# A change to a kernel

A Trainium2 kernel in Tile for eight cores. Each change is traced through the code before it is run; then its result is given, and at the end why.

## The inputs

From the reference program:

~~~python
kernel_name = 'mk_decoder_postln_d1_seqx_r8_f8f59e'
~~~

The reference program's inputs, by name, type and shape, before any split over the cores:

~~~text
x: bfloat16 [16, 100, 128]
ctx_1024: bfloat16 [16, 1444, 128]
fside_Bx16_0: bfloat16 [16, 16]
L0_attn_g_norm: bfloat16 [128]
L0_attn_w_qkv: bfloat16 [128, 384]
L0_attn_b_qkv: bfloat16 [384]
L0_attn_w_proj: bfloat16 [128, 128]
L0_attn_b_proj: bfloat16 [128]
L0_xattn_ln1_w: bfloat16 [128]
L0_xattn_ln1_b: bfloat16 [128]
L0_xattn_ln2_w: bfloat16 [128]
L0_xattn_ln2_b: bfloat16 [128]
L0_xattn_Wq: bfloat16 [128, 1024]
L0_xattn_Wkv: bfloat16 [128, 2048]
L0_xattn_Wout: bfloat16 [1024, 128]
L0_ffn_w_q: bfloat16 [128, 2048]
L0_ffn_bn_gamma: bfloat16 [2048]
L0_ffn_bn_beta: bfloat16 [2048]
L0_ffn_keys: bfloat16 [8, 32, 2, 128]
L0_ffn_down_embed: bfloat16 [1024, 128]
L0_ffn_up_embed: bfloat16 [1024, 128]
~~~

## The kernel

This version passes the check below.

~~~python
import ml_dtypes
import numpy as np
import concourse.bass as bass
from concourse import mybir
F = mybir.ActivationFunctionType
A = mybir.AluOpType
X = mybir.AxisListType.X
f32 = mybir.dt.float32
bf = mybir.dt.bfloat16
SH = ("core_a", "core_b", "hbm")
B, S, D, H, DH, C = 2, 100, 128, 16, 64, 1444
NC = 12
CR = [128] * 11 + [36]
BIG = 2.0 ** 60
LN3 = 1.0986122886681098
NT = B * S
NU = 13
NP = NU * 16
def input_shard_spec():
    return {
        "x": (SH, None, None),
        "ctx_1024": (SH, None, None),
        "fside_Bx16_0": (SH, None),
    }
def _consts():
    half = D // 2
    inv = (1.0 / np.power(np.float32(10000.0), np.arange(half, dtype=np.float32) / np.float32(half))).astype(np.float32)
    ang = (np.arange(S, dtype=np.float32)[:, None] * inv[None]).astype(np.float64)
    c = np.round(np.cos(ang)).T
    s = np.round(np.sin(ang)).T
    cosT = np.concatenate([c, c], 0)
    sinT = np.concatenate([-s, s], 0)
    ident = np.eye(D)
    c0 = np.eye(D)
    c0[0, :] = -1.0
    c0[0, 0] = 0.0
    pack = np.concatenate([ident, c0, cosT, cosT, sinT, sinT], 1).astype(ml_dtypes.bfloat16)
    k = np.arange(128)[:, None] % 64
    r2 = (k == np.arange(64)[None]).astype(np.float32)
    i = np.arange(1024)[None] // 32
    j = np.arange(1024)[None] % 32
    sel = (k == i).astype(np.float32) + (k == 32 + j).astype(np.float32)
    m = (np.arange(128)[:, None] % 16 == np.arange(16)[None]).astype(np.float32)
    pack2 = np.concatenate([r2, sel, m], 1).astype(ml_dtypes.bfloat16)
    return pack, pack2
def kernel(tc, ins, outs):
    nc = tc.nc
    V, G, AC, PE, SP = nc.vector, nc.gpsimd, nc.scalar, nc.tensor, nc.sync
    ins = {k: v[(slice(None),) * len(v.shape)] for k, v in ins.items()}
    out = outs[0][:, :, :]
    p1, p2 = _consts()
    cst = nc.inline_tensor(p1, name="cpack")
    cst2 = nc.inline_tensor(p2, name="cpack2")
    from contextlib import ExitStack
    with ExitStack() as es:
        cp = es.enter_context(tc.sbuf_pool(name="const", bufs=1))
        wk = es.enter_context(tc.sbuf_pool(name="work", bufs=2))
        ep = es.enter_context(tc.sbuf_pool(name="epool", bufs=4))
        psc = es.enter_context(tc.psum_pool(name="psc", bufs=2))
        pm = es.enter_context(tc.psum_pool(name="pm", bufs=2))
        es2 = ExitStack()
        pu = es2.enter_context(tc.psum_pool(name="pu", bufs=1))
        kept = {}
        def T(shape, dt, name):
            if name not in kept:
                kept[name] = cp.tile(shape, dt, name=name)
            return kept[name]
        def mm(o, l, r, start=True, stop=True, **k):
            return PE.matmul(o, lhsT=l, rhs=r, start=start, stop=stop, **k)
        AC.preload_act_table_set("natural_log_exp_and_others")
        xs = T([S, B, D], bf, "xs")
        SP.dma_start(out=xs[:], in_=ins["x"].rearrange("b s d -> s b d"))
        cpk = T([D, 656], bf, "cpk")
        SP.dma_start(out=cpk[:], in_=cst[:, :])
        ident, c0, rope = cpk[:, 0:128], cpk[:, 128:256], cpk[:, 256:656]
        wqkv = T([D, 384], bf, "wqkv")
        SP.dma_start(out=wqkv[:], in_=ins["L0_attn_w_qkv"])
        vr = T([37, D], bf, "vr")
        for i, n in enumerate(["L0_attn_g_norm", "L0_xattn_ln1_w", "L0_xattn_ln1_b", "L0_xattn_ln2_w", "L0_xattn_ln2_b"]):
            (AC if i < 3 else SP).dma_start(out=vr[i : i + 1, :], in_=ins[n].unsqueeze(0))
        ctxs = []
        def load_ctx(b):
            ct = T([128, NC, D], bf, f"ctx{b}")
            for lo, hi in ((0, 6), (6, 11)):
                SP.dma_start(out=ct[:, lo:hi, :], in_=ins["ctx_1024"][b, lo * 128 : hi * 128, :].rearrange("(c p) d -> p c d", p=128))
            SP.dma_start(out=ct[0:36, 11, :], in_=ins["ctx_1024"][b, 1408:1444, :])
            ctxs.append(ct)
        bqkv = T([128, 384], bf, "bqkv")
        V.memset(bqkv[:], 0.0)
        G.dma_start(out=bqkv[0:1, :], in_=ins["L0_attn_b_qkv"].unsqueeze(0))
        G.dma_start(out=vr[5:21, :], in_=ins["L0_ffn_bn_gamma"].rearrange("(r d) -> r d", d=D))
        G.dma_start(out=vr[21:37, :], in_=ins["L0_ffn_bn_beta"].rearrange("(r d) -> r d", d=D))
        load_ctx(0)
        wproj = T([D, D], bf, "wproj")
        SP.dma_start(out=wproj[:], in_=ins["L0_attn_w_proj"])
        bproj = T([S, D], bf, "bproj")
        G.dma_start(out=bproj[:], in_=ins["L0_attn_b_proj"].unsqueeze(0).broadcast_to([S, D]))
        fb = T([128, B * H], bf, "fb")
        G.dma_start(out=fb[:], in_=ins["fside_Bx16_0"].rearrange("b h -> (b h)").unsqueeze(0).broadcast_to([128, B * H]))
        wkv = T([D, 2048], bf, "wkv")
        SP.dma_start(out=wkv[:, 0:1024], in_=ins["L0_xattn_Wkv"][:, 0:1024])
        wq = T([D, 1024], bf, "wq")
        SP.dma_start(out=wq[:], in_=ins["L0_xattn_Wq"])
        SP.dma_start(out=wkv[:, 1024:2048], in_=ins["L0_xattn_Wkv"][:, 1024:2048])
        wout = T([D, 8, D], bf, "wout")
        SP.dma_start(out=wout[:], in_=ins["L0_xattn_Wout"].rearrange("(c p) d -> p c d", p=128))
        load_ctx(1)
        wfq = T([D, 2048], bf, "wfq")
        SP.dma_start(out=wfq[:], in_=ins["L0_ffn_w_q"])
        keys = T([D, 4, D], bf, "keys")
        SP.dma_start(out=keys[:], in_=ins["L0_ffn_keys"].rearrange("h k p d -> (h k p) d").rearrange("(c r) d -> r c d", r=128))
        cpk2 = T([D, 1104], bf, "cpk2")
        SP.dma_start(out=cpk2[:], in_=cst2[:, :])
        R2, SEL, SM = cpk2[:, 0:64], cpk2[:, 64:1088], cpk2[:, 1088:1104]
        down = T([D, 8, D], bf, "down")
        SP.dma_start(out=down[:], in_=ins["L0_ffn_down_embed"].rearrange("(c p) d -> p c d", p=128))
        up = T([D, 8, D], bf, "up")
        SP.dma_start(out=up[:], in_=ins["L0_ffn_up_embed"].rearrange("(c p) d -> p c d", p=128))
        SMx = T([128, 16, 32], bf, "SMx")
        epsA = T([128, 1], f32, "epsA")
        V.memset(epsA[:], 1e-6)
        epsL = T([128, 1], f32, "epsL")
        V.memset(epsL[:], 1e-5)
        epsQ = T([128, 1], f32, "epsQ")
        V.memset(epsQ[:], 1e-10)
        ones = T([128, S], bf, "ones")
        V.memset(ones[:], 1.0)
        def rstd(dst, src, eps, scale=1.0):
            t = wk.tile(list(src.shape), f32, name="lnv", tag="lnv")
            n = src.shape[0]
            AC.activation(t[:], src, F.Ln, bias=eps[0:n, :], scale=scale)
            AC.activation(dst, t[:], F.Exp, scale=-0.5)
        def stats(src, n):
            st = wk.tile([n, 6], f32, name="st6", tag="st6")
            mv = wk.tile([n, 2], f32, name="mv2", tag="mv2")
            V.bn_stats(st[:], src)
            V.bn_aggr(mv[:], st[:])
            return mv
        vp = psc.tile([128, 37], bf, name="vp", tag="sc")
        PE.transpose(vp[:], vr[:], ident[0:37, 0:37])
        vc = T([128, 37], f32, "vc")
        V.tensor_copy(vc[:], vp[:])
        gn, l1w, l1b, l2w, l2b = (vc[:, i : i + 1] for i in range(5))
        gam, bet = vc[:, 5:21], vc[:, 21:37]
        base = T([S, B, D], f32, "base")
        x1 = T([S, B, D], f32, "x1")
        lnT = T([128, B, S], bf, "lnT")
        asc = LN3 / float(np.sqrt(np.float32(D)))
        wsw = T([D, 2, D], bf, "wsw")
        bsw = T([128, 2, D], bf, "bsw")
        wv4, bv4 = wqkv[:, 0:256].rearrange("p (i k) -> p i k", i=2), bqkv[:, 0:256].rearrange("p (i k) -> p i k", i=2)
        for t in range(2):
            G.tensor_copy(bsw[:, :, t * 64 : t * 64 + 64], bv4[:, :, 64 - t * 64 : 128 - t * 64])
            G.tensor_copy(wsw[:, :, t * 64 : t * 64 + 64], wv4[:, :, 64 - t * 64 : 128 - t * 64])
        def self_attn(b):
            slots = [(pu, "u0"), (pu, "u1")] if b == 0 else [(pm, "m"), (pm, "m")]
            turn = [0]
            def pt(shape, dt, name):
                pool, tag = slots[turn[0] % 2]
                turn[0] += 1
                return pool.tile(shape, dt, name=name, tag=tag)
            ssq = wk.tile([S, 1], f32, name="ssq", tag="ssq")
            junk = wk.tile([S, D], f32, name="junk", tag="junk")
            xb = xs[:, b, :]
            V.scalar_tensor_tensor(junk[:], xb, 1.0, xb, A.mult, A.mult, accum_out=ssq[:])
            yield
            rs = wk.tile([S, 1], f32, name="rs", tag="rs")
            rstd(rs[:], ssq[:], epsA, 1.0 / D)
            yield
            dhi = wk.tile([S, S], bf, name="dhi", tag="dhi")
            dlo = wk.tile([S, S], bf, name="dlo", tag="dlo")
            V.tensor_scalar(dhi[:], ident[0:S, 0:S], rs[:], None, A.mult)
            V.scalar_tensor_tensor(dlo[:], ident[0:S, 0:S], rs[:], dhi[:], A.mult, A.subtract)
            yield
            hps = pt([128, S], f32, "hps")
            mm(hps[:], xb, dhi[:], True, False)
            mm(hps[:], xb, dlo[:], False, True)
            yield
            hh = wk.tile([128, S], bf, name="hh", tag="hh")
            hl = wk.tile([128, S], bf, name="hl", tag="hl")
            V.tensor_scalar(hh[:], hps[:], gn, None, A.mult)
            V.scalar_tensor_tensor(hl[:], hps[:], gn, hh[:], A.mult, A.subtract)
            yield
            qk = pt([128, 4, S], f32, "qk")
            for i in range(4):
                o = qk[:, i, :]
                w, wb = (wqkv[:, i * 128 : i * 128 + 128], bqkv[:, i * 128 : i * 128 + 128]) if i < 2 else (wsw[:, i - 2], bsw[:, i - 2])
                mm(o, wb, ones[:], i == 0, False, skip_group_check=True)
                mm(o, w, hh[:], False, False, skip_group_check=True)
                mm(o, w, hl[:], False, i == 3, skip_group_check=True)
            vps = pt([S, D], f32, "vps")
            mm(vps[:], ones[:], bqkv[:, 256:384], True, False)
            mm(vps[:], hh[:], wqkv[:, 256:384], False, False)
            mm(vps[:], hl[:], wqkv[:, 256:384], False, True)
            yield
            t1 = wk.tile([128, 4, S], f32, name="t1", tag="t1")
            qr = wk.tile([128, 2, S], f32, name="qr", tag="qr")
            V.tensor_tensor(t1[:], qk[:], rope.rearrange("p (i s) -> p i s", s=S), A.mult)
            V.tensor_tensor(qr[:], t1[:, 0:2], t1[:, 2:4], A.add)
            yield
            vsb = wk.tile([S, D], bf, name="vsb", tag="vsb")
            AC.copy(vsb[:], vps[:])
            sps = pt([S, S], f32, "sps")
            mm(sps[:], qr[:, 0, :], qr[:, 1, :])
            yield
            mx = wk.tile([S, 1], f32, name="mx", tag="mx")
            V.tensor_reduce(mx[:], sps[:], axis=X, op=A.max)
            nmx = wk.tile([S, 1], f32, name="nmx", tag="nmx")
            V.tensor_scalar(nmx[:], mx[:], -asc, None, A.mult)
            yield
            ee = wk.tile([S, S], bf, name="ee", tag="ee")
            esum = wk.tile([S, 1], f32, name="esum", tag="esum")
            AC.activation(ee[:], sps[:], F.Exp, bias=nmx[:], scale=asc, accum_out=esum[:])
            yield
            etp = pt([S, S], bf, "etp")
            PE.transpose(etp[:], ee[:], ident[0:S, 0:S])
            yield
            et = wk.tile([S, S], bf, name="et", tag="et")
            V.tensor_copy(et[:], etp[:])
            ers = wk.tile([S, 1], f32, name="ers", tag="ers")
            V.reciprocal(ers[:], esum[:])
            yield
            ops = pt([128, S], f32, "ops")
            mm(ops[:], vsb[:], et[:])
            yield
            oT = wk.tile([128, S], bf, name="oT", tag="oT")
            V.tensor_copy(oT[:], ops[:])
            yield
            yps = pt([S, D], f32, "yps")
            mm(yps[:], oT[:], wproj[:])
            yield
            G.tensor_tensor(base[:, b, :], xb, xb, A.add)
            G.tensor_tensor(base[:, b, :], base[:, b, :], bproj[:], A.add)
            pre = wk.tile([S, D], f32, name="pre", tag="pre")
            V.scalar_tensor_tensor(pre[:], yps[:], ers[:], base[:, b, :], A.mult, A.add)
            yield
            mv = stats(pre[:], S)
            yield
            r2 = wk.tile([S, 1], f32, name="r2", tag="r2")
            rstd(r2[:], mv[:, 1:2], epsQ, 1.0 + 1e-5)
            yield
            xh = wk.tile([S, D], bf, name="xh", tag="xh")
            V.tensor_scalar(xh[:], pre[:], mv[:, 0:1], r2[:], A.subtract, A.mult)
            yield
            ltp = pt([128, S], bf, "ltp")
            PE.transpose(ltp[:], xh[:], ident[0:S, 0:S])
            yield
            lnop[b] = V.tensor_scalar(lnT[:, b, :], ltp[:], l2w, l2b, A.mult, A.add)
            yield
            late.append((b, pre, mv))
        late, lnop = [], {}
        def after(i, j):
            tc.add_manual_dep(i.ins, j.ins.name, mybir.DependencyInfo(mybir.DependencyClass.NoSync, mybir.DependencyReason.DATA), reason="keep this order")
        def make_x1():
            b, pre, mv = late.pop(0)
            r1 = wk.tile([S, 1], f32, name="r1", tag="r1")
            rstd(r1[:], mv[:, 1:2], epsL)
            G.tensor_scalar(x1[:, b, :], pre[:], mv[:, 0:1], r1[:], A.subtract, A.mult)
        zs, zTs = [], []
        def ctx_norm(b):
            st = wk.tile([128, NC, 6], f32, name="cst6", tag="cst6")
            V.memset(st[:], 1.0)
            for c in range(NC):
                r = CR[c]
                i = V.bn_stats(st[0:r, c, :], ctxs[b][0:r, c, :])
                if b == 1:
                    after(i, lnop[0])
                yield
            mu = wk.tile([128, NC], f32, name="cmu", tag="cmu")
            dm = wk.tile([128, NC], f32, name="cdm", tag="cdm")
            m2 = wk.tile([128, NC], f32, name="cm2", tag="cm2")
            V.tensor_tensor(mu[:], st[:, :, 1], st[:, :, 4], A.add)
            V.tensor_tensor(dm[:], st[:, :, 1], st[:, :, 4], A.subtract)
            V.tensor_tensor(m2[:], st[:, :, 2], st[:, :, 5], A.add)
            yield
            V.scalar_tensor_tensor(dm[:], dm[:], 32.0, dm[:], A.mult, A.mult)
            V.tensor_scalar(mu[:], mu[:], 0.5, None, A.mult)
            V.tensor_tensor(m2[:], m2[:], dm[:], A.add)
            rc = wk.tile([128, NC], f32, name="rc", tag="rc")
            yield
            rstd(rc[:], m2[:], epsL, 1.0 / D)
            yield
            nm = wk.tile([128, NC], f32, name="cnm", tag="cnm")
            V.scalar_tensor_tensor(nm[:], mu[:], -1.0, rc[:], A.mult, A.mult)
            z = T([128, NC, D], bf, f"z{b}")
            zT = T([128, NC, D], bf, f"zT{b}")
            G.memset(z[:, 11, :], 0.0)
            G.memset(zT[:, 11, :], 0.0)
            def apply(eng, cc):
                r = CR[cc]
                eng.tensor_scalar(z[0:r, cc, :], ctxs[b][0:r, cc, :], mu[0:r, cc : cc + 1], rc[0:r, cc : cc + 1], A.subtract, A.mult)
            if b == 1:
                for cc in range(NC):
                    apply(V if cc % 2 else G, cc)
                    if cc % 2:
                        yield
            for g in range(3):
                p = psc.tile([128, 13, D], bf, name="zp", tag="sc") if b == 0 else pm.tile([128, 4, D], bf, name="zpm", tag="m")
                for c in range(4):
                    cc = g * 4 + c
                    r = CR[cc]
                    if b == 0 and cc >= 8:
                        apply(G, cc)
                    elif b == 0 and cc in (1, 3):
                        AC.activation(z[0:r, cc, :], ctxs[b][0:r, cc, :], F.Identity, bias=nm[0:r, cc : cc + 1], scale=rc[0:r, cc : cc + 1])
                    elif b == 0:
                        apply(V, cc)
                    PE.transpose(p[:, c, 0:r], z[0:r, cc, :], ident[0:r, 0:r])
                    if b == 0 and cc == 5:
                        for i in range(9):
                            PE.transpose(p[:, 4 + i, :], ident, ident)
                    yield
                if g < 2:
                    AC.copy(zT[:, g * 4 : g * 4 + 4, :], p[:, 0:4])
                else:
                    AC.copy(zT[:, 8:11, :], p[:, 0:3, :])
                    AC.copy(zT[:, 11, 0:36], p[:, 3, 0:36])
            G.memset(z[:, 0:11, 0:1], 1.0)
            G.memset(z[0:36, 11, 0:1], 1.0)
            zs.append(z)
            zTs.append(zT)
        dw = T([128, D], bf, "dw")
        AT = T([128, D], bf, "AT")
        wkT = T([128, 8, D], bf, "wkT")
        wv2 = T([128, 1024], bf, "wv2")
        f1 = T([128, B, 8], f32, "f1")
        f0 = T([128, 8, B, 2], bf, "f0")
        G.memset(f0[:], 0.0)
        wqT = T([128, 8, D], bf, "wqT")
        cb = T([128, 8, B, 2], f32, "cb")
        Ah = {(b, g): T([128, 8, D], bf, f"A{b}{g}") for b in range(B) for g in range(2)}
        kpad = T([128, 8, 2, 4, 32], bf, "kpad")
        kp2 = T([128, 8, 2, 4, 32], bf, "kp2")
        ktc = T([128, 2, 8, 32], bf, "ktc")
        ktg = T([128, 2, 8, 32], f32, "ktg")
        beh = T([128, 16, 2], bf, "beh")
        b0 = T([128, 8], f32, "b0")
        dnT = T([128, 1024], bf, "dnT")
        def prep_small():
            G.tensor_scalar(dw[:], ident, l1w, None, A.mult)
            fbv = fb[:].rearrange("p (b c t) -> p b c t", b=B, t=2)
            for t in range(2):
                sl = slice(t * 64, t * 64 + 64)
                G.tensor_copy(f0[sl, :, :, t], fbv[sl, :, :, t].rearrange("p b c -> p c b"))
                G.tensor_scalar(f1[sl], fbv[sl, :, :, t], 1.0, None, A.add)
            G.tensor_scalar(AT[:], c0, l1w, None, A.mult)
            G.tensor_copy(AT[:, 0:1], l1b)
        def prep_wq(g):
            p = pm.tile([128, 4, D], bf, name="wqp", tag="m")
            for c in range(4):
                PE.transpose(p[:, c, :], wq[:, (g * 4 + c) * 128 : (g * 4 + c) * 128 + 128], ident)
            (AC.copy if g == 0 else V.tensor_copy)(wqT[:, g * 4 : g * 4 + 4, :], p[:])
        def prep_wk(g):
            p = pm.tile([128, 4, D], f32, name="wkp", tag="m")
            for c in range(4):
                mm(p[:, c, :], wkv[:, (g * 4 + c) * 128 : (g * 4 + c) * 128 + 128], dw[:])
            (AC.copy if g == 0 else V.tensor_copy)(wkT[:, g * 4 : g * 4 + 4, :], p[:])
        def prep_f(b, g):
            wqs = wk.tile([128, 4, D], bf, name="wqs", tag="wqs")
            G.tensor_tensor(wqs[:], wqT[:, g * 4 : g * 4 + 4, :], f1[:, b, g * 4 : g * 4 + 4].unsqueeze(2).broadcast_to([128, 4, D]), A.mult)
            return wqs
        def prep_A(b, g, wqs):
            ps = [pm.tile([128, 4, D], f32, name="Ap", tag="m") for _ in range(2)]
            for c in range(4):
                for t in range(2):
                    sl = slice(t * 64, t * 64 + 64)
                    mm(ps[t][:, c, :], wqs[sl, c, :], wkT[sl, g * 4 + c, :], skip_group_check=True)
            yield
            for t in (1, 0):
                o = Ah[b, g][:].rearrange("p (c t) d -> p c t d", t=2)[:, :, t, :]
                (AC.copy if t == 0 and b == 0 and g == 0 else V.tensor_copy)(o, ps[t][:])
                yield
        def prep_cb():
            p = pm.tile([128, 8, B * 2], f32, name="cbp", tag="m")
            for c in range(8):
                mm(p[:, c, :], wkT[:, c, :], f0[:, c].rearrange("p b t -> p (b t)"), skip_group_check=True)
            V.tensor_copy(cb[:].rearrange("p c b t -> p c (b t)"), p[:])
        def prep_wv():
            for g in range(2):
                p = pm.tile([128, 512], f32, name="wvp", tag="m")
                mm(p[:], AT[:], wkv[:, 1024 + g * 512 : 1536 + g * 512])
                V.tensor_copy(wv2[:, g * 512 : g * 512 + 512], p[:])
        def prep_dn():
            p = psc.tile([128, 1024], bf, name="dp", tag="sc")
            for c in range(8):
                PE.transpose(p[:, c * 128 : c * 128 + 128], down[:, c, :], ident)
            AC.copy(dnT[:], p[:])
        def prep_keys():
            after(V.memset(kpad[:], 0.0), lastq[0])
            after(V.memset(kp2[:], 0.0), lastq[0])
            p = psc.tile([128, 512], bf, name="kp", tag="sc")
            for c in range(4):
                PE.transpose(p[:, c * 128 : c * 128 + 128], keys[:, c, :], ident)
            pv = p[:].rearrange("p (h k t) -> p h k t", k=32, t=2)
            for t in range(2):
                AC.copy(ktc[:, t], pv[:, :, :, t])
                for r in range(2):
                    G.tensor_copy(kpad[:, :, t, 2 * r + t, :], ktc[:, t])
                G.tensor_tensor(ktg[:, t], ktc[:, t], gam[:, t * 8 : t * 8 + 8].unsqueeze(2).broadcast_to([128, 8, 32]), A.mult)
            G.tensor_copy(beh[:, :, 0], bet)
            G.tensor_tensor(beh[:, :, 1], bet, beh[:, :, 0], A.subtract)
            p = psc.tile([128, 8, 2], f32, name="b0p", tag="sc")
            for h in range(8):
                for t in range(2):
                    mm(p[:, h], kpad[:, h, t].rearrange("p a k -> p (a k)"), beh[:, t * 8 + h], h == 0 and t == 0, h == 7 and t == 1, skip_group_check=True)
            V.tensor_reduce(b0[:], p[:], axis=X, op=A.add)
        x2 = T([S, B, D], f32, "x2")
        x2T = T([128, NT], bf, "x2T")
        qTf = T([128, 16, NP], bf, "qTf")
        G.memset(qTf[:, :, NT:NP], 0.0)
        bst = T([128, B, 16, 6], f32, "bst")
        G.memset(bst[:, 1, 12:16, :], 0.0)
        xsum = T([128, 2, 4], f32, "xsum")
        gT = T([128, 8, NP], bf, "gT")
        G.memset(gT[:, :, NT:NP], 0.0)
        lastq = [None]
        def make_q(b, g):
            first = b == 0 and g == 0
            qq = wk.tile([128, 2, 4 * S], bf, name="qq", tag="qq", bufs=4)
            ps = [pm.tile([128, 4, S], f32, name="qp", tag="m") for _ in range(2)]
            if first:
                for k in range(2):
                    for c in range(2):
                        for t in range(2):
                            mm(ps[k][:, c * 2 + t, :], wkT[:, k * 2 + c, :], f0[:, k * 2 + c, 0, t : t + 1].broadcast_to([128, S]), c + t == 0, False, skip_group_check=True)
                yield
            for k in range(2):
                for j in range(4):
                    mm(ps[k][:, j, :], Ah[b, g][:, k * 4 + j, :], lnT[:, b, :], not first and j == 0, j == 3, skip_group_check=True)
                o = qq[:, k, :].rearrange("p (j s) -> p j s", s=S)
                if first:
                    (AC.copy if k else V.tensor_copy)(o, ps[k][:])
                else:
                    lastq[0] = V.tensor_tensor(
                        o.rearrange("p (c t) s -> p c t s", t=2),
                        ps[k][:].rearrange("p (c t) s -> p c t s", t=2),
                        cb[:, g * 4 + k * 2 : g * 4 + k * 2 + 2, b, :].unsqueeze(3).broadcast_to([128, 2, 2, S]),
                        A.add,
                    )
            if first:
                hot = psc.tile([128, 8, D], bf, name="hot2", tag="sc")
                for i in range(7):
                    PE.transpose(hot[:, i, :], ident, ident)
            qqs[b, g] = qq
            yield
        def segment(b, g, qq, hooks):
            U = [pu.tile([128, 400], f32, name=f"U{t}", tag=f"u{t}") for t in range(2)]
            Es = []
            def av(c):
                for t in range(2):
                    mm(U[t][:], zs[b][:, c, :], Es[c][:, t, :], c == 0, c == NC - 1)
            for c in range(NC):
                sc = psc.tile([128, 2, 512], f32, name="sc", tag="sc")
                for t in range(2):
                    mm(sc[:, t, 0:400], zTs[b][:, c, :], qq[:, t, :])
                E = ep.tile([128, 2, 400], bf, name="E", tag="E")
                AC.activation(E[:], sc[:, :, 0:400], F.Exp, scale=DH ** -0.5)
                Es.append(E)
                if c > 1:
                    av(c - 2)
                if c in hooks:
                    hooks[c]()
            av(NC - 2)
            av(NC - 1)
            Us = [wk.tile([128, 400], bf, name=f"Us{t}", tag=f"Us{t}") for t in range(2)]
            V.tensor_copy(Us[0][:], U[0][:])
            AC.copy(Us[1][:], U[1][:])
            return Us
        rdens = T([S, B * 2, 8], f32, "rdens")
        def seg_out(b, g, Us):
            den = pm.tile([S, 8], f32, name="den", tag="m")
            for j in range(8):
                t, c = j // 4, j % 4
                mm(den[:, j : j + 1], Us[t][:, c * S : c * S + S], ident[:, 0:1], skip_group_check=True)
            rden = rdens[:, b * 2 + g, :]
            V.reciprocal(rden, den[:])
            O = pm.tile([S, 8, DH], f32, name="O", tag="m")
            for j in range(8):
                t, c = j // 4, j % 4
                h = g * 8 + j
                mm(O[:, j, :], Us[t][:, c * S : c * S + S], wv2[:, h * DH : h * DH + DH], skip_group_check=True)
            onorm = wk.tile([S, 8, DH], bf, name="onorm", tag="onorm")
            V.tensor_tensor(onorm[:], O[:], rden.unsqueeze(2).broadcast_to([S, 8, DH]), A.mult)
            oTp = pm.tile([128, 4, S], bf, name="oTp", tag="m")
            of = onorm[:].rearrange("s h e -> s (h e)")
            for c in range(4):
                PE.transpose(oTp[:, c, :], of[:, c * 128 : c * 128 + 128], ident[0:S, 0:S])
            oT2 = wk.tile([128, 4, S], bf, name="oT2", tag="oT2", bufs=3)
            V.tensor_copy(oT2[:], oTp[:])
            return oT2
        def batch_out(b, oT2s, again=False):
            y = pm.tile([S, D], f32, name="y", tag="m")
            for c in range(8):
                mm(y[:], oT2s[c // 4][:, c % 4, :], wout[:, c, :], c == 0, c == 7)
            pre2 = wk.tile([S, D], f32, name="pre2", tag="pre2")
            V.tensor_tensor(pre2[:], y[:], x1[:, b, :], A.add)
            mv = stats(pre2[:], S)
            r1 = wk.tile([S, 1], f32, name="r1", tag="r1")
            rstd(r1[:], mv[:, 1:2], epsL)
            x2b = wk.tile([S, D], bf, name="x2b", tag="x2b")
            V.tensor_scalar(x2b[:], pre2[:], mv[:, 0:1], r1[:], A.subtract, A.mult)
            G.tensor_scalar(x2[:, b, :], pre2[:], mv[:, 0:1], r1[:], A.subtract, A.mult)
            xp = pm.tile([128, S], bf, name="xp", tag="m")
            PE.transpose(xp[:], x2b[:], ident[0:S, 0:S])
            V.tensor_copy(x2T[:, b * S : b * S + S], xp[:])
            if b == 1:
                AC.preload_act_table_set("gelu_apprx_tanh_and_others")
            evac = []
            def fq(g, pool, tag):
                p = pool.tile([128, 4, S], f32, name="fq", tag=tag)
                for c in range(4):
                    cc = g * 4 + c
                    mm(p[:, c, :], wfq[:, cc * 128 : cc * 128 + 128], x2T[:, b * S : b * S + S], c == 0, c == 3, skip_group_check=True)
                if b == 1 and g == 3:
                    for c in range(4):
                        AC.activation(qTf[:, 12 + c, S:NT], p[:, c, :], F.Copy, accum_out=xsum[:, 0, c : c + 1])
                        sqj = wk.tile([128, S], bf, name="sqj", tag="sqj")
                        AC.activation(sqj[:], p[:, c, :], F.Square, accum_out=xsum[:, 1, c : c + 1])
                    return
                for c in range(4):
                    V.bn_stats(bst[:, b, g * 4 + c, :], p[:, c, :])
                evac.append(lambda: (V.tensor_copy if b == 1 and g == 2 else AC.copy)(qTf[:, g * 4 : g * 4 + 4, b * S : b * S + S], p[:]))
                if b == 0 or again:
                    evac.pop()()
            def gelu(g):
                p = psc.tile([128, 2, 512], f32, name="gp", tag="sc")
                for c in range(4):
                    cc = g * 4 + c
                    mm(p[:, c // 2, (c % 2) * NT : (c % 2) * NT + NT], dnT[:, cc * 128 : cc * 128 + 128], x2T[:], c % 2 == 0, c % 2 == 1, skip_group_check=True)
                AC.activation(gT[:, g * 4 : g * 4 + 4, 0:NT].rearrange("p (a c) s -> p a c s", a=2), p[:, :, 0:400].rearrange("p a (c s) -> p a c s", s=NT), F.Gelu_apprx_tanh)
            if b == 0 or again:
                for g in range(4):
                    fq(g, pm, "m")
            if b == 1 and not again:
                fq(3, pu, "u1")
                fq(0, pm, "m")
                fq(1, pm, "m")
                fq(2, pu, "u0")
            if b == 1:
                for f in evac[0:2]:
                    f()
                gelu(0)
                gelu(1)
                AC.preload_act_table_set("natural_log_exp_and_others")
                for f in evac[2:]:
                    f()
        def run(g):
            for _ in g:
                pass
        def chain(*gs):
            for g in gs:
                yield from g
        a0, a1 = self_attn(0), self_attn(1)
        cn0, cn1 = ctx_norm(0), ctx_norm(1)
        prep_small()
        G.tensor_copy(SMx[:], SM.unsqueeze(2).broadcast_to([128, 16, 32]))
        ET = mybir.EngineType
        qqs = {}
        q00 = make_q(0, 0)
        with tc.manual_schedule(engines={ET.PE, ET.DVE, ET.Activation}):
            for step, _ in enumerate(a0):
                if step == 10:
                    prep_wq(0)
                    prep_wk(0)
                    A00 = prep_A(0, 0, prep_f(0, 0))
                if step == 12:
                    hot = psc.tile([128, 12, D], bf, name="hot0", tag="sc")
                    for i in range(12):
                        PE.transpose(hot[:, i, :], ident, ident)
                if step in (14, 16, 17):
                    next(A00)
                if step == 19:
                    next(q00)
                for _ in range(0 if step < 5 else 1 if step in (15, 16, 17) else 2):
                    next(cn0, None)
            run(cn0)
            run(q00)
        def take(g, n):
            for _ in range(n):
                next(g, None)
        def h_A(b, g):
            run(prep_A(b, g, prep_f(b, g)))
        def h_q(b, g):
            run(make_q(b, g))
        oT = {}
        def h_out(b, g, Us):
            oT[b, g] = seg_out(b, g, Us)
        hk = {1: make_x1, 2: lambda: prep_wk(1)}
        for c in range(3, 12):
            hk[c] = lambda: (take(a1, 3), take(cn1, 2))
        for c, f in {3: lambda: (prep_wq(1), prep_cb()), 4: lambda: h_A(0, 1), 6: lambda: h_q(0, 1)}.items():
            hk[c] = lambda f=f: (f(), take(a1, 3), take(cn1, 2))
        U00 = segment(0, 0, qqs[0, 0], hk)
        run(a1)
        make_x1()
        hk1 = {c: (lambda: take(cn1, 2)) for c in range(2, 12)}
        hk1[0] = prep_wv
        hk1[1] = lambda: h_out(0, 0, U00)
        hk1[3] = lambda: h_A(1, 0)
        hk1[5] = lambda: (h_q(1, 0), take(cn1, 2))
        hk1[7] = lambda: (h_A(1, 1), take(cn1, 2))
        hk1[9] = lambda: (run(cn1), h_q(1, 1))
        U01 = segment(0, 1, qqs[0, 1], hk1)
        U10 = segment(1, 0, qqs[1, 0], {1: lambda: h_out(0, 1, U01), 4: lambda: batch_out(0, [oT[0, 0], oT[0, 1]])})
        U11 = segment(1, 1, qqs[1, 1], {1: lambda: h_out(1, 0, U10)})
        with tc.manual_schedule(engines={mybir.EngineType.Activation}):
            h_out(1, 1, U11)
            prep_dn()
            prep_keys()
            batch_out(1, [oT[1, 0], oT[1, 1]])
        def safe_segment(b, g):
            Us = [wk.tile([128, 400], bf, name=f"Us{t}", tag=f"Us{t}") for t in range(2)]
            zTf = zTs[b][:].rearrange("p c s -> p (c s)")
            for j in range(8):
                t, c = j // 4, j % 4
                q = qqs[b, g][:, t, c * S : c * S + S]
                s0 = psc.tile([S, 2, 512], f32, name="s0", tag="sc")
                s1 = pm.tile([S, 512], f32, name="s1", tag="m")
                for k in range(2):
                    mm(s0[:, k, :], q, zTf[:, k * 512 : k * 512 + 512])
                mm(s1[:], q, zTf[:, 1024:1536])
                m3 = wk.tile([S, 2], f32, name="m3", tag="m3")
                V.tensor_reduce(m3[:, 0:1], s0[:].rearrange("p a b -> p (a b)"), axis=X, op=A.max)
                V.tensor_reduce(m3[:, 1:2], s1[:, 0 : C - 1024], axis=X, op=A.max)
                mx = wk.tile([S, 1], f32, name="mxs", tag="mxs")
                V.tensor_reduce(mx[:], m3[:], axis=X, op=A.max)
                V.tensor_scalar(mx[:], mx[:], -(DH ** -0.5), None, A.mult)
                Eq = wk.tile([S, 1536], bf, name="Eq", tag="Eq")
                V.memset(Eq[:, 1408:1536], 0.0)
                AC.activation(Eq[:, 0:1024], s0[:].rearrange("p a b -> p (a b)"), F.Exp, bias=mx[:], scale=DH ** -0.5)
                AC.activation(Eq[:, 1024:C], s1[:, 0 : C - 1024], F.Exp, bias=mx[:], scale=DH ** -0.5)
                Et = wk.tile([128, NC, S], bf, name="Et", tag="Et")
                for k in range(3):
                    ep4 = pm.tile([128, 4, S], bf, name="ep4", tag="m")
                    for i in range(4):
                        PE.transpose(ep4[:, i, :], Eq[:, (k * 4 + i) * 128 : (k * 4 + i) * 128 + 128], ident[0:S, 0:S])
                    V.tensor_copy(Et[:, k * 4 : k * 4 + 4, :], ep4[:])
                u = pm.tile([128, S], f32, name="us", tag="m")
                for k in range(NC):
                    mm(u[:], zs[b][:, k, :], Et[:, k, :], k == 0, k == NC - 1)
                V.tensor_copy(Us[t][:, c * S : c * S + S], u[:])
            return Us
        loc = T([128, 33], f32, "loc")
        G.memset(loc[:], 0.0)
        ok = wk.tile([S, B * 16], f32, name="ok", tag="ok")
        rdf = rdens[:].rearrange("p a b -> p (a b)")
        V.tensor_scalar(ok[:], rdf, 1e-30, None, A.is_ge)
        ok2 = wk.tile([S, B * 16], f32, name="ok2", tag="ok2")
        V.scalar_tensor_tensor(ok2[:], rdf, 1e25, ok[:], A.is_le, A.mult, accum_out=loc[0:S, 32:33])
        es2.close()
        psx = es.enter_context(tc.psum_pool(name="psx", bufs=1))
        def ffn():
            bv = bst[:].rearrange("p b c (e k) -> p b c e k", k=3)
            sq = wk.tile([128, B, 16, 2], f32, name="sq", tag="sq")
            mcp = wk.tile([128, B, 16, 2], f32, name="mcp", tag="mcp")
            V.tensor_copy(mcp[:], bv[:, :, :, :, 1])
            mf, sf = mcp[:].rearrange("p b c e -> p (b c e)"), sq[:].rearrange("p b c e -> p (b c e)")
            V.scalar_tensor_tensor(sf, mf, 50.0, mf, A.mult, A.mult)
            V.tensor_tensor(sq[:], sq[:], bv[:, :, :, :, 2], A.add)
            V.tensor_reduce(loc[:, 0:16], mcp[:].rearrange("p b c e -> p c b e"), axis=mybir.AxisListType.XY, op=A.add)
            V.tensor_reduce(loc[:, 16:32], sq[:].rearrange("p b c e -> p c b e"), axis=mybir.AxisListType.XY, op=A.add)
            V.scalar_tensor_tensor(loc[:, 12:16], xsum[:, 0], 0.02, loc[:, 12:16], A.mult, A.add)
            V.tensor_tensor(loc[:, 28:32], xsum[:, 1], loc[:, 28:32], A.add)
            every = T([128, 8, 33], f32, "every")
            with tc.collective(replica_groups=[list(range(8))], shared_outs=[every[:]], sems=1) as cc:
                (recv,) = cc.sems
                cc.remote_dma_broadcast_einops(every[:], loc[:], remote_sem=recv, repeat="R p f -> S p R f")
                cc.wait_inc(recv, 16, acquire=[every[:]])
            hot = pm.tile([128, 512], f32, name="hot1", tag="m")
            for _ in range(10):
                mm(hot[:], wfq[:, 0:128], wfq[:, 0:512])
            tot = T([128, 33], f32, "tot")
            V.tensor_reduce(tot[:], every[:].rearrange("p r c -> p c r"), axis=X, op=A.add)
            msq = T([128, 16], f32, "msq")
            V.scalar_tensor_tensor(msq[:], tot[:, 0:16], 1.0 / 1024.0, tot[:, 0:16], A.mult, A.mult)
            var = T([128, 16], f32, "var")
            V.scalar_tensor_tensor(var[:], tot[:, 16:32], 1.0 / 1600.0, msq[:], A.mult, A.subtract)
            rb = T([128, 16], f32, "rb")
            rstd(rb[:], var[:], epsL)
            nmh = T([128, 16, 2], bf, "nmh")
            V.tensor_scalar(nmh[:, :, 0], tot[:, 0:16], -1.0 / 32.0, None, A.mult)
            V.scalar_tensor_tensor(nmh[:, :, 1], tot[:, 0:16], -1.0 / 32.0, nmh[:, :, 0], A.mult, A.subtract)
            kpv = kp2[:].rearrange("p h t (r u) k -> p t u h r k", u=2)
            rbb = [rb[:, t * 8 : t * 8 + 8].unsqueeze(2).broadcast_to([128, 8, 32]) for t in range(2)]
            V.tensor_tensor(kpv[:, 0, 0], ktg[:, 0].unsqueeze(2).broadcast_to([128, 8, 2, 32]), rb[:, 0:8].unsqueeze(2).unsqueeze(3).broadcast_to([128, 8, 2, 32]), A.mult)
            G.tensor_tensor(kp2[:, :, 1, 3, :], ktg[:, 1], rbb[1], A.mult)
            V.tensor_tensor(kp2[:, :, 1, 1, :], ktg[:, 1], rbb[1], A.mult)
            kpf = kp2[:].rearrange("p h t a k -> p h t (a k)")
            bsp = pm.tile([128, 8, 2], f32, name="bsp", tag="m")
            for h in range(8):
                for t in range(2):
                    mm(bsp[:, h], kpf[:, h, t], nmh[:, t * 8 + h], h == 0 and t == 0, h == 7 and t == 1, skip_group_check=True)
            sTs = []
            for q in range(4):
                if q % 2 == 0:
                    sT = psc.tile([128, 2, NP], f32, name="sT", tag="sc")
                else:
                    sT = psx.tile([128, 2, NP], f32, name="sTx", tag="x") if q == 1 else pm.tile([128, 2, NP], f32, name="sTm", tag="m")
                sTs.append(sT)
                for j in range(2):
                    h = q * 2 + j
                    for t in range(2):
                        mm(sT[:, j], kpf[:, h, t], qTf[:, t * 8 + h, :], j == 0 and t == 0, j == 1 and t == 1, skip_group_check=True)
            bs = T([128, 8], f32, "bs")
            V.tensor_reduce(bs[:], bsp[:], axis=X, op=A.add)
            V.tensor_tensor(bs[:], bs[:], b0[:], A.add)
            u16 = lambda a: a.rearrange("p (u j) -> p u j", j=16)
            sfs = T([128, 2, NP], f32, "sfs")
            hl = T([128, NU, 8, 16], bf, "hl")
            for h in (2, 0, 3, 1, 4, 5, 6, 7):
                o = sTs[h // 2][:, h % 2]
                hlh = hl[:, :, h, :]
                if h < 2:
                    AC.activation(sfs[:, h], o, F.Identity, bias=bs[:, h : h + 1])
                    G.tensor_copy(hlh, u16(sfs[:, h]))
                    G.tensor_tensor(hlh[64:128], u16(sfs[64:128, h]), hlh[64:128], A.subtract)
                else:
                    AC.activation(hlh, u16(o), F.Identity, bias=bs[:, h : h + 1])
                    V.scalar_tensor_tensor(hlh[64:128], u16(o[64:128]), bs[64:128, h : h + 1], hlh[64:128], A.add, A.subtract)
            def tok(u):
                return 16 * u
            def hu(u):
                return hl[:, u].rearrange("p h j -> p (h j)")
            top = T([128, NU, 2, 8], f32, "top")
            prod = T([128, NU, 20], f32, "prod")
            t8 = T([128, NU, 8], f32, "t8")
            am = T([128, NU], f32, "am")
            thr = T([128, NU], f32, "thr")
            d8 = T([128, NU, 8], f32, "d8")
            zz = T([128, NU], f32, "zz")
            tb = T([128, NU], f32, "tb")
            rz = T([128, NU], f32, "rz")
            xs0 = T([128, NU, 2, 32], f32, "xs0")
            ex = T([128, NU, 32], f32, "ex")
            ey = T([128, NU, 32], bf, "ey")
            exn = T([128, NU, 32], bf, "exn")
            def sums(lo, hi):
                sr = pm.tile([128, 8, 64], f32, name="sr", tag="m")
                for u in range(lo, hi):
                    mm(sr[:, u - lo, :], hu(u), R2, skip_group_check=True)
                return sr
            def maxes(lo, a, b, sr):
                for u in range(a, b):
                    for t in range(2):
                        V.max(top[:, u, t, :], sr[:, u - lo, t * 32 : t * 32 + 32])
            def pairs(lo, hi):
                k = hi - lo
                tx, ty = top[:, lo:hi, 0, :], top[:, lo:hi, 1, :]
                bc = lambda a, i, n: a[:, :, i : i + 1].broadcast_to([128, k, n])
                G.tensor_tensor(prod[:, lo:hi, 0:8], bc(tx, 0, 8), ty, A.add)
                G.tensor_tensor(prod[:, lo:hi, 8:12], bc(tx, 1, 4), ty[:, :, 0:4], A.add)
                G.tensor_tensor(
                    prod[:, lo:hi, 12:16].rearrange("p u (a b) -> p u a b", b=2),
                    tx[:, :, 2:4].unsqueeze(3).broadcast_to([128, k, 2, 2]),
                    ty[:, :, 0:2].unsqueeze(2).broadcast_to([128, k, 2, 2]),
                    A.add,
                )
                G.tensor_tensor(prod[:, lo:hi, 16:20], tx[:, :, 4:8], bc(ty, 0, 4), A.add)
            def top_b(lo, hi, sr):
                k = hi - lo
                s8 = t8[:, lo:hi]
                V.tensor_reduce(am[:, lo:hi], top[:, lo:hi, :, 0:8:7], axis=mybir.AxisListType.XY, op=A.max, apply_absolute_value=True)
                for u in range(lo, hi):
                    V.max(t8[:, u, :], prod[:, u, :])
                V.scalar_tensor_tensor(thr[:, lo:hi], am[:, lo:hi], -(2.0 ** -20), s8[:, :, 7], A.mult, A.add)
                V.tensor_tensor(d8[:, lo:hi], s8, s8[:, :, 0:1].broadcast_to([128, k, 8]), A.subtract)
                V.tensor_scalar(tb[:, lo:hi], thr[:, lo:hi], -BIG, 1.0, A.mult, A.add)
                V.tensor_tensor(xs0[:, lo:hi], sr[:, 0:k, :].rearrange("p u (t k) -> p u t k", t=2), top[:, lo:hi, :, 0:1].broadcast_to([128, k, 2, 32]), A.subtract)
            def exps(lo, hi):
                AC.activation(d8[:, lo:hi], d8[:, lo:hi], F.Exp)
                AC.activation(ex[:, lo:hi], xs0[:, lo:hi, 0], F.Exp)
                AC.activation(ey[:, lo:hi], xs0[:, lo:hi, 1], F.Exp)
            def top_c(lo, hi):
                k = hi - lo
                V.tensor_reduce(zz[:, lo:hi], d8[:, lo:hi], axis=X, op=A.add)
                V.reciprocal(rz[:, lo:hi], zz[:, lo:hi])
                G.tensor_tensor(exn[:, lo:hi], ex[:, lo:hi], rz[:, lo:hi].unsqueeze(2).broadcast_to([128, k, 32]), A.mult)
            wgt = T([128, 8, NP], bf, "wgt")
            sds, pes, Ws, SXs, wts = {}, {}, {}, {}, {}
            v3 = lambda a: a.rearrange("p (i j) -> p i j", j=32)
            def u_sd(u, n=1):
                if u % 3 == 2:
                    sd = psx.tile([128, 2, 512], f32, name="sdx", tag="x")
                else:
                    sd = psc.tile([128, 2, 512], f32, name="sd", tag="sc")
                for t in list(range(2)) * n:
                    mm(sd[:, t, :], hu(u), SEL[:, t * 512 : t * 512 + 512])
                sds[u] = sd[:].rearrange("p a b -> p (a b)")
            def u_mask(u):
                pe = ep.tile([128, 1024], bf, name="pe", tag="pe", bufs=6)
                AC.activation(pe[:], sds[u], F.Relu, bias=tb[:, u : u + 1], scale=BIG)
                pes[u] = pe
            def u_sx(u):
                SX = ep.tile([128, 16, 32], bf, name="SX", tag="SX", bufs=5)
                (V if u in (3, 5, 7, 9) else G).tensor_tensor(SX[:], SMx[:], exn[:, u].unsqueeze(1).broadcast_to([128, 16, 32]), A.mult)
                SXs[u] = SX
            def u_w(u):
                W = ep.tile([128, 1024], bf, name="W", tag="W")
                V.tensor_tensor(v3(W[:]), v3(pes[u][:]), ey[:, u].unsqueeze(1).broadcast_to([128, 32, 32]), A.min)
                Ws[u] = W
            def u_mm(u):
                wt = pm.tile([128, 8, 16], f32, name="wt", tag="m")
                for i in range(32):
                    r = i % 4 * 32
                    mm(wt[r : r + 32, i // 4, :], Ws[u][:, i * 32 : i * 32 + 32], SXs[u][:, :, i], skip_group_check=True)
                wts[u] = wt
            def u_gate(u):
                o, gt = wgt[:, :, 16 * u : 16 * u + 16], gT[:, :, 16 * u : 16 * u + 16]
                V.tensor_tensor(o, wts[u][:], gt, A.mult)
            lasts = []
            def tail(b):
                fo = psc.tile([S, D], f32, name="fo", tag="sc")
                for c in range(8):
                    mm(fo[:], wgt[:, c, b * S : b * S + S], up[:, c, :], c == 0, c == 7)
                yield
                pre3 = wk.tile([S, D], f32, name="pre3", tag="pre3")
                V.tensor_tensor(pre3[:], fo[:], x2[:, b, :], A.add)
                yield
                mv = stats(pre3[:], S)
                yield
                r1 = wk.tile([S, 1], f32, name="r1", tag="r1")
                rstd(r1[:], mv[:, 1:2], epsL)
                yield
                x3 = T([S, D], bf, f"x3_{b}")
                lasts.append(V.tensor_scalar(x3[:], pre3[:], mv[:, 0:1], r1[:], A.subtract, A.mult))
                yield
            def send(b):
                allx = T([S, 8, D], bf, f"allx{b}")
                with tc.collective(replica_groups=[list(range(8))], shared_outs=[allx[:]], sems=1) as cc:
                    (recv,) = cc.sems
                    cc.remote_dma_broadcast_einops(allx[:], kept[f"x3_{b}"][:], remote_sem=recv, repeat="R p f -> S p R f")
                    cc.wait_inc(recv, 16, acquire=[allx[:]])
                SP.dma_start(out=out.rearrange("(r b) s d -> b s r d", b=B)[b], in_=allx[:])
            t0 = tail(0)
            with tc.manual_schedule(engines={ET.PE, ET.DVE, ET.Activation, ET.Pool}):
                s0 = sums(0, 3)
                s1 = sums(3, 8)
                u_sd(0, 2)
                maxes(0, 0, 3, s0)
                pairs(0, 3)
                maxes(3, 3, 6, s1)
                top_b(0, 3, s0)
                u_mask(0)
                exps(0, 3)
                s2 = sums(8, 13)
                u_sd(1, 2)
                u_sd(2)
                maxes(3, 6, 8, s1)
                pairs(3, 8)
                top_c(0, 3)
                u_sx(0)
                u_mask(1)
                maxes(8, 8, 11, s2)
                top_b(3, 8, s1)
                u_mask(2)
                exps(3, 8)
                u_sd(3, 2)
                maxes(8, 11, 13, s2)
                pairs(8, 13)
                u_sx(1)
                u_w(0)
                top_c(3, 8)
                u_sx(2)
                u_mask(3)
                u_sd(4, 2)
                u_mm(0)
                u_mask(4)
                u_sd(5, 2)
                u_w(1)
                u_mask(5)
                u_mm(1)
                u_gate(0)
                u_sd(6, 2)
                u_mask(6)
                top_b(8, 13, s2)
                u_w(2)
                exps(8, 13)
                u_mm(2)
                u_gate(1)
                u_sx(3)
                u_w(3)
                u_sx(4)
                u_mm(3)
                top_c(8, 13)
                for u in range(3, 13):
                    if u + 4 < 13:
                        u_sd(u + 4)
                        u_mask(u + 4)
                    if u > 3:
                        u_w(u)
                    if u >= 10:
                        next(t0)
                    if 4 < u + 2 < 13:
                        u_sx(u + 2)
                    if u > 3:
                        u_mm(u)
                    u_gate(u - 1)
                    if u in (8, 11):
                        next(t0)
                send(0)
                u_gate(12)
                t1 = tail(1)
                next(t1)
                for _ in t1:
                    pass
            send(1)
            return lasts[-1]
        last = ffn()
        goodb = T([128, 1], bf, "goodb")
        V.tensor_copy(goodb[:], kept["tot"][:, 32:33])
        cnt = pm.tile([1, 1], f32, name="cnt", tag="m")
        mm(cnt[:], goodb[:], ones[:, 0:1])
        flag = T([1, 1], mybir.dt.int32, "flag")
        V.tensor_copy(flag[:], cnt[:])
        loads, vals = nc.values_load_multi_w_load_instructions(flag[0:1, 0:1])
        for ld in loads:
            tc.add_manual_dep(ld.ins, last.ins.name, mybir.DependencyInfo(mybir.DependencyClass.NoSync, mybir.DependencyReason.DATA), reason="load the flag after the last row norm")
        with tc.If(vals[0] != 8 * S * B * 16):
            for b in range(B):
                for g in range(2):
                    h_out(b, g, safe_segment(b, g))
                batch_out(b, [oT[b, 0], oT[b, 1]], True)
            ffn()
~~~

## The check

Each version is built for the chip and then run in the instruction-level simulator with its race detector on. The run must end, and the outputs must be finite and agree with the reference within bounds. A version can fail by a data race, a semaphore race, a deadlock, NaN or inf, wrong values, a read of memory that it has not written, or a refusal by the build. The simulator fills memory that was never written with NaN and refuses most reads of bytes that still belong to an earlier tile. Tile gives a tile its slot at its first write; tiles of one tag take their slots in the order in which the code first writes them, while other ready work may be reordered; a deadlock over slots is found when the kernel is built.

## Change 1, to the kernel above

~~~diff
--- before.py
+++ after.py
@@ -128,6 +128,9 @@
         def rstd(dst, src, eps, scale=1.0):
             t = wk.tile(list(src.shape), f32, name="lnv", tag="lnv")
             n = src.shape[0]
+            if eps is epsL and scale == 1.0:
+                G.tensor_scalar(dst, src, 1e-5, -0.5, A.add, A.pow)
+                return
             AC.activation(t[:], src, F.Ln, bias=eps[0:n, :], scale=scale)
             AC.activation(dst, t[:], F.Exp, scale=-0.5)
         def stats(src, n):
~~~

### Trace

1. The single hunk in `rstd`: when `eps is epsL and scale == 1.0`, `G.tensor_scalar(dst, src, 1e-5, -0.5, A.add, A.pow)` writes `dst` and returns. The `lnv` tile and the two ACT instructions (Ln, Exp) are skipped on that branch. Touched: `dst` and `src` of the matching callers, tag `lnv`, the reads of `epsL`, and the Pool and ACT queues.

2. Which callers match? `self_attn` passes `epsA, 1.0 / D` and `epsQ, 1.0 + 1e-5`; neither is `epsL`. `ctx_norm` passes `epsL, 1.0 / D`, and 1/128 is not 1.0, so it keeps Ln and Exp and still reads `epsL[0:n]`. The branch is taken by `make_x1`, `batch_out`, `rstd(rb[:], var[:], epsL)` in `ffn`, and `tail`. `epsL` is assigned before `rstd` is defined, so the name is bound.

3. Is the formula the same? Old: exp(-0.5·ln(v + 1e-5)), where `V.memset(epsL[:], 1e-5)`. New: op0 adds 1e-5, then op1 raises to -0.5. The argument order matches `G.tensor_scalar(x1[:, b, :], pre[:], mv[:, 0:1], r1[:], A.subtract, A.mult)`: out, in, scalar1, scalar2, op0, op1. With v = 1, both give about 0.999995. If op0 and op1 were swapped the result would be v^1e-5 - 0.5, but the order is right.

4. Could the base be negative and give NaN? `mv[:, 1:2]` is the variance from `bn_aggr`, non-negative. For `rb`, `var` is tot/1600 minus the squared mean over real batch data; the old Ln had the same domain, v + 1e-5 > 0. The bases reaching pow are exactly those that reached Ln.

5. Are the operands legal for Pool? The Trainium skill's PSUM page says GpSimd cannot access PSUM. `mv`, `r1`, `var` and `rb` come from `wk.tile` or `T`, both SBUF pools, f32. Shapes are [100,1] to [100,1] and [128,16] to [128,16]; `mv[:, 1:2]` starts 4 bytes in, aligned to f32. Whether Pool accepts `A.pow` as the second operation is not stated by the Trainium skill; nothing printed forbids it, and this remains the open point for H.

6. Does `dst` get written before its readers, with ordering? In `make_x1`, Pool writes `r1` and the next Pool instruction reads it as a pointer scalar. The GPSIMD page warns that successive Pool instructions are no barrier between Q7 cores; here partition p is written and read by the core that owns p, and the access is a tracked tile dependency besides. In `batch_out`, `x2b` on V and `x2` on G both read `r1`, so V now waits on Pool rather than ACT. In `ffn`, `rb` is read by V and G products, again through tracked tiles.

7. Slots: `r1` has two slots and first writers in code order: x1(0), x1(1), batch_out(0), batch_out(1), tail(0), tail(1). The third needs x1(0)'s Pool reader done, which depends on nothing later. `lnv` loses tiles, so nothing new contends for it.

8. Does the manual order with Pool included close a cycle? `t0` advances at u=8 (`fo`), 10 (`pre3`), 11 (`stats`), 11 again after `u_gate(10)` (`rstd`), and 12 (`x3`). The new Pool instruction therefore falls at u=11, when `4 < u + 2 < 13` is false, so no `u_sx` follows it. Its input comes from V's `bn_aggr`, issued earlier; V's `x3` follows it. `fo` reads tokens 0..99, covered by gates 0..6, issued before u=8. All edges point backward in program order.

9. In `tail(1)` the Pool instruction stands after `send(0)`. Even if that collective's wait occupies Pool, it waits for every core's `x3_0`, and no core's `x3_0` depends on `tail(1)`. Thus delay only. `send(1)` follows `x3_1` on every core alike.

10. Activation tables: `batch_out(1)` loads the gelu set after `rstd`, then reloads `natural_log_exp_and_others`. The removed Ln and Exp leave no function outside its set; `exps` still runs after the reload. Early in `ffn`, ACT simply has two instructions fewer.

11. Weighing: values, domains, writers, slots and queue orders all close. The riskiest new access is Pool's write of `r1` in `tail(1)` behind `send(0)`, closed by `x3` being the only reader, with `send(0)` needing only `x3_0`. A remaining doubt is legality of `A.pow` on Pool. The forecast is a pass.

Verdict before the run: it passes the check (chance of passing: 82 in 100).

### Result

The version was refused by the build.

~~~text
AssertionError: tensor_scalar on nc.gpsimd: op0=add and op1=pow must each be one of bypass, add, subtract, mult, max, min, is_equal, is_gt, is_ge, is_le, is_lt, the Pool engine's TENSOR_SCALAR op set (neuron-cc: NCC_IXCG966 "Instruction engine check failed (Pool)"; a bit-vector op pair is a Vector-engine-only form there, NCC_IBIR766). not_equal and the bit-vector ops run on nc.vector.tensor_scalar; divide, pow, mod and abs_max on neither engine's tensor_scalar
~~~

## Trying a fix

Step 5 left this legality open: the message names op0=add and op1=pow on nc.gpsimd and refuses pow on either engine's tensor_scalar. To stay off ACT, the repair must form the reciprocal root for `epsL` without pow, since moving this `tensor_scalar` to the Vector engine cannot help.

~~~diff
--- before.py
+++ after.py
@@ -130,5 +130,11 @@
             n = src.shape[0]
             if eps is epsL and scale == 1.0:
-                G.tensor_scalar(dst, src, 1e-5, -0.5, A.add, A.pow)
+                G.tensor_scalar(dst, src, 1.0 + 1e-5, 0.5, A.add, A.mult)
+                for _ in range(12):
+                    V.reciprocal(t[:], dst)
+                    V.scalar_tensor_tensor(t[:], src, 1e-5, t[:], A.add, A.mult)
+                    G.tensor_tensor(dst, dst, t[:], A.add)
+                    G.tensor_scalar(dst, dst, 0.5, None, A.mult)
+                V.reciprocal(dst, dst)
                 return
             AC.activation(t[:], src, F.Ln, bias=eps[0:n, :], scale=scale)
~~~

Pool adds and halves, the Vector engine divides by reciprocal: s becomes (s + a/s)/2, twelve times from (1 + a)/2. Even a = 1e-5 settles in about eleven rounds, so the root matches Ln and Exp closely. Every operation already occurs on its engine here. New risks are many Pool-Vector handoffs in the manual order, all backward in code order, and variances far above 1e6. No new tag is added; a pass is expected. Chance of passing: 86 in 100.

The patched version passed the check.

The pass confirms that the patch cures the fault in the check; it was not run on a chip. The branch stays off ACT, but gives up the single instruction for 50, with Pool and Vector handoffs. "without pow" is too broad: the message refuses it in `tensor_scalar`. "Every operation already occurs" holds for single ops; the pair `A.add, A.mult` appears in no printed instruction of the starting kernel.

## Why change 1 failed

The message supplies the rule: legality of an ALU op belongs to the instruction form and engine together, and it is tested when the instruction is built. Before the change, `rstd` got the inverse root from the ACT functions `F.Ln` and `F.Exp`, so no `tensor_scalar` had to take a power.

On a chip. The build refuses this version, so no program exists and nothing reaches a chip.

The trace in hindsight. Step 5 went wrong. It checked memory, dtype and shape, then wrote of `A.pow` that "nothing printed forbids it", and step 11 forecast a pass over that open point. Silence was taken as permission. In the passing kernel every Pool `tensor_scalar` uses only `A.mult`, `A.add` or `A.subtract`, and `rstd` builds the inverse root from `F.Ln` and `F.Exp`. That did not prove a refusal, but it left the new op without support, and the chance of a pass should have been set lower.

Step 1 says that the `lnv` tile is skipped, and step 7 that `lnv` loses tiles. `t = wk.tile(...)` stands before the new branch and still runs; only the tile's accesses are gone. Since a tile takes its slot at its first write, the conclusion that nothing new contends held for that version. The patched version writes `t` again, now from the Vector engine, and passed. Step 7's list of `r1` writers also leaves out the calls inside `tc.If`.

Step 8's five advances of `t0`, at u=8, 10, 11, 11 and 12, are counted rightly, and the fourth reaches `rstd`. The refused version never ran, so its ordering claims were not tested; the pass is for the patched version's different instructions.

To carry over. When a change gives a Pool or Vector `tensor_scalar` an ALU op the kernel has not used in that instruction on that engine, check the op against the list for that engine and instruction form. `pow` is refused there and in the Vector engine's `tensor_scalar`; an op that nothing printed supports is not thereby illegal, but it is a reason to lower the forecast.
